# A change to a kernel

A Trainium2 kernel in raw Bass. Each change is traced through the code before it is run; then its result is given, and at the end why.

## The inputs

From the reference program:

~~~python
kernel_name = 'mk_adaln_d1_jaxref_r8_5e3a0b'
~~~

The reference program's inputs, by name, type and shape:

~~~text
L0_attn_x: float32 [4, 1024, 128]
L0_attn_W_q: float32 [128, 128]
L0_attn_W_k: float32 [128, 128]
L0_attn_W_v: float32 [128, 128]
L0_attn_W_o: float32 [128, 128]
L0_ffn_sg: float32 [352, 128]
L0_ffn_su: float32 [352, 128]
L0_ffn_sd: float32 [128, 352]
L0_ffn_rg: float32 [7, 352, 128]
L0_ffn_ru: float32 [7, 352, 128]
L0_ffn_rd: float32 [7, 128, 352]
L0_ffn_wr: float32 [7, 128]
L0_ffn_rb: float32 [7]
L0_c: float32 [4, 128]
L0_wmod: float32 [128, 768]
~~~

## The kernel

This version passes the check below. Parts that the changes do not touch are left out, as marked.

~~~python
from contextlib import ExitStack
import numpy as np
import concourse.bass as bass
from concourse import mybir
F32 = mybir.dt.float32
BF16 = mybir.dt.bfloat16
I32 = mybir.dt.int32
F32R = mybir.dt.float32r
ALU = mybir.AluOpType
ACT = mybir.ActivationFunctionType
AX = mybir.AxisListType
B, S, D = 4, 1024, 128
NH, DK = 16, 8
HQ = 4
NG = NH // HQ
NQ = B * NG
T = 128
TB = S // T
NT = B * TB
CH = 512
NP = 3
RUNS = ((0, NP), (0, 2), (0, 1))
KR = sum(b - a for a, b in RUNS) * DK
HG = 64
KS = HG - NP
HC = HQ // 2
VW = 32
NE, NI = 7, 352
EX = NE + 1
IC = [(0, 128), (128, 128), (256, 96)]
EPS = 1e-5
SCALE = float(DK) ** -0.5
LOW = -3.0e38
CG = CH // T
DW = CH // 2
KW = S + DW
TOP = 2
GRP = 2
GB = B // GRP
GT = NT // GRP
GC = GB * S // CH
NC = GRP * GC
STG = (TOP * GB * S + NE * (T - 1)) // T
ST = GRP * STG
RW = D + 2 * NE
SB = 4
SU = 3 * SB
CST, _at = {}, 0
for _name, _w in (("before", T), ("ones", T), ("steps", GT), ("tiles", STG), ("token", NT), ("pad", RW), ("spare", ST)):
# ... lines 50 to 57 stand in the diff
    [(3, 0, CH, True)],
    [(4, CH, T, True), (6, CH, 3 * T, True)],
    [(7, CH, CH, True)],
# ... lines 61 to 70 stand in the diff
    return [tuple(sorted(rows[k:k + 2])) for k in range(0, len(rows), 2)]
def whole_pieces(j, paired):
    masked = [("masked", 2 * j + g, tuple((q, k0, w) for q, k0, w, _ in bank))
              for bank in HEAD_BANKS if bank[0][3] for g in range(2)]
    return masked + [("plain", 2 * j + g, ((q, 0, CH),)) for q in range(CG, TB) if q not in paired for g in range(2)]
def left_pieces(j, paired):
    return [("left", 2 * j + g, rows) for rows in halves(paired) for g in range(2)]
def early_pieces(j, paired):
    inner, units, out = whole_pieces(j, paired), halves(paired), []
    for t, rows in enumerate(units):
        part = inner[len(inner) * t // len(units):len(inner) * (t + 1) // len(units)]
        out += [("diff", 2 * j + g, rows) for g in range(2)] + part[:2]
        out += [("left", 2 * j + g, rows) for g in range(2)] + part[2:]
    return out
def piece_cost(kind, what):
    return len(what) * (DW + 75) if kind == "left" else sum(w + 70 for _, _, w in what)
def quad_pieces(n):
    near = [(n + 1,) + x for x in left_pieces(0, PAIRED[0]) + whole_pieces(1, PAIRED[1]) + left_pieces(1, PAIRED[1])]
# ... lines 89 to 110 stand in the diff
        for u in units[1:]:
            order += [("turn", u), ("project", u - 1)]
        order.append(("project", units[-1]))
        first = 3 * SLOTS if n == NQ - 2 else 2
        plan += [(first + k * (NS * SLOTS - first - 2) // len(order), kind, n, None, u)
# ... lines 116 to 122 stand in the diff
        out += [e for e in plan if e[0] == x]
    return out
def first_pieces():
    out = [(None, kind, 0, h, what) for j in range(HC) for kind, h, what in early_pieces(j, range(CG, TB))]
    out.append((None, "shift", 0, None, None))
    early = early_pieces(0, PAIRED[0])
    return out + [(None, kind, 1, h, what) for kind, h, what in early if kind != "left"]
RING_PIECES, RING_AT = [], {}
for _n, _pieces in [("first", first_pieces())] + [(n, quad_pieces(n)) for n in range(NQ)] + [("last", [(None, "norm", NQ - 1, None, 1)])]:
    RING_AT[_n] = range(len(RING_PIECES), len(RING_PIECES) + len(_pieces))
    RING_PIECES += _pieces
RING_INDEX = {e[1:]: x for x, e in enumerate(RING_PIECES)}
BY_ACT = {kind: [x for x, e in enumerate(RING_PIECES) if e[1] == kind] for kind in ("shift", "diff")}
BY_DVE = [x for x, e in enumerate(RING_PIECES) if e[1] not in BY_ACT]
TAKEN = {x: t for which in (BY_DVE, *BY_ACT.values()) for t, x in enumerate(which)}
LEFT_OF = {(e[2], e[3], q): x for x, e in enumerate(RING_PIECES) if e[1] == "left" for q in e[4]}
ABOVE = [[(RING_PIECES[x][2], RING_PIECES[x][3], q) for q in RING_PIECES[x][4]] for x in BY_ACT["diff"]]
ABOVE += [[(n + ahead, 2 * j + g, q) for g in range(2)] for n in range(NQ) for _, (ahead, j, q) in sorted(DIFF_AT.items()) if n + ahead < NQ]
ABOVE_AT = {key: t for t, keys in enumerate(ABOVE) for key in keys}
SHIFT_STEP = {RING_PIECES[x][2]: RING_PIECES[x][0] // SLOTS for x in BY_ACT["shift"] if RING_PIECES[x][0] is not None}
LAST_MAX = {n: max(x for x, e in enumerate(RING_PIECES) if e[2] == n and e[3] is not None) for n in range(NQ)}
FIRST_MAX = {n: min(x for x, e in enumerate(RING_PIECES) if e[2] == n and e[3] is not None) for n in range(NQ)}
def adaln_block(nc, x_d, wq_d, wk_d, wv_d, wo_d, sw_g_d, sw_u_d, sw_d_d, wr_d, rb_d, c_d, wmod_d,
                cos_d, sin_d, eye_d, tri_d, cst_d, ones_d, out_d):
    qs_d = nc.dram_tensor("q_parts_scratch", [NQ, NP, DK * HQ, S], BF16, kind="Internal").ap()
    ks_d = nc.dram_tensor("k_parts_scratch", [NQ, NP, DK * HQ, KW], BF16, kind="Internal").ap()
    slot_d = nc.dram_tensor("slot_rows_scratch", [ST * T, RW], F32, kind="Internal").ap()
    y_d = nc.dram_tensor("routed_results_scratch", [TOP * B * S + ST * T, D], F32, kind="Internal").ap()
    ctx = ExitStack()
    with ctx:
# ... lines 153 to 182 left out
        oT = sb("oT", [D, 2, CH])
        wr = sb("wr", [D, NE])
        hT = sb("hT", [D, 2, CH])
        att = ExitStack()
        v_all = sb("v_all", [T, NQ, TB, HQ * DK], at=att)
        qa, ka = [None] * 3, [None] * 3
        for m in (1, 2, 0):
            qa[m] = sb(f"qa{m}", [128, HC * S], BF16, at=att)
            ka[m] = sb(f"ka{m}", [128, HC * KW], BF16, at=att)
        above = sb("above", [T, HQ, TB - CG, DW], at=att)
        kd = sb("kd", [128, 2, DW], at=att)
        sb("spare", [T, 12 * CH - T - HQ * (TB - CG) * DW - 2 * DW - 3 * HC * DW // 2], at=att)
        v4 = [sb(f"v4_{m}", [T, TB, HQ, VW], at=att) for m in range(3)]
        tri = sb("tri", [T, CH], at=att)
        rowmax = [sb(f"rowmax{m}", [T, HQ, TB], at=att) for m in range(3)]
        leftmax = [sb(f"leftmax{m}", [T, HQ, TB - CG], at=att) for m in range(3)]
        mparts = [sb(f"mparts{m}", [HQ * TB, NP, T], BF16, at=att) for m in range(3)]
        mrest = sb("mrest", [HQ * TB, T], at=att)
        mneg = sb("mneg", [HQ * TB, T], at=att)
        junk = sb("junk", [T, RING, CH], at=att)
        outT = sb("outT", [128, 2, CH], at=att)
        recip = sb("recip", [T, CG, HQ], at=att)
# ... lines 205 to 212 left out
        cos = sb("cos", [128, S], at=pre)
        sin = sb("sin", [128, S], at=pre)
        rot = sb("rot", [128, 2, 2, 2, CH], at=pre)
        qk_parts = sb("qk_parts", [128, 2, 2, NP, KW], BF16, at=pre)
        pre.close()
        probs = [sb(f"probs{m}", [T, HQ, CH], at=att) for m in range(4)]
# ... lines 219 to 221 left out
        wds = sb("wds", [128, len(IC), D], at=att)
        wds_gated = sb("wds_gated", [128, B, len(IC), D], at=att)
# ... lines 224 to 232 left out
        wd = sb("wd", [128, NE, len(IC), D], at=moe)
# ... lines 234 to 250 left out
        slot = sb("slot", [T, TOP, NT], I32, at=moe)
# ... lines 252 to 257 left out
        sgs = sb("sgs", [128, 3, CH], at=shared_only)
        hid = sb("hid", [128, 2, len(IC), CH], at=shared_only)
# ... lines 260 to 264 left out
        hidT = sb("hidT", [128, 2, len(IC), T], at=moe)
        y_s = sb("y_s", [T, SB, D], at=moe)
        ps = ctx.enter_context(nc.psum_tensor("ps", [128, 8, CH], F32))
# ... lines 268 to 291 left out
        s_seen_act, s_seen_pool, s_seen_dve = sem("s_seen_act"), sem("s_seen_pool"), sem("s_seen_dve")
# ... lines 293 to 305 left out
        s_qk_in = [sem(f"s_qk_in{m}") for m in range(3)]
# ... lines 307 to 320 left out
        s_scores = sem("s_scores")
        s_exp = sem("s_exp")
        s_mask = sem("s_mask")
        s_pv = sem("s_pv")
# ... lines 325 to 387 left out
        def quad(i, r):
            return 3 * i + r
# ... lines 390 to 395 left out
        def ring_taken(eng, x):
            if x >= 0:
                eng.wait_ge({"shift": s_shift_free, "diff": s_above}.get(RING_PIECES[x][1], s_ring_free), TAKEN[x] + 1)
# ... lines 399 to 405 left out
        def tile(i, r, lag):
            t = SU * i + (r - lag)
            if isinstance(t, int) and not 0 <= t < ST:
# ... lines 409 to 412 left out
        GROUPED = 7
# ... lines 414 to 417 left out
        def needs(eng, semaphore, value):
            if not (isinstance(value, int) and value <= 0):
                eng.wait_ge(semaphore, value)
        @block.sync
        def _(sp):
# ... lines 423 to 429 left out
            for m in range(3):
                for g in range(2):
                    sp.dma_start(ka[m][g * HG + KR:(g + 1) * HG, :], ones_d.bitcast(BF16)).then_inc(s_ones, 16)
                    sp.dma_start(qa[m][g * HG + KR:g * HG + KS, :], ones_d[0:KS - KR, 0:HC * S // 2].bitcast(BF16)).then_inc(s_ones, 16)
            def spill(b):
                for p, cut in enumerate((s_hi, s_mid, s_parts)):
                    for w, scr in enumerate((qs_d, ks_d)):
# ... lines 437 to 441 left out
                        sp.dma_start(dst, qk_parts[:, b % 2, w, p, 0:KW if w else S]).then_inc(s_spill[b % 2], 16)
            def load_quad(i, r):
                n, m = quad(i, r), r % 3
                q = qs_d[n].rearrange("p (d j g) s -> g (p d) j s", j=HC, g=2)
                k = ks_d[n].rearrange("p (d j g) s -> g (p d) j s", j=HC, g=2)
                for g in range(2):
                    at = g * HG
                    for first, stop in RUNS:
                        rows_in = (stop - first) * DK
                        q0, k0 = first * DK, (NP - stop) * DK
                        dst_q = qa[m][at:at + rows_in, :].rearrange("r (j s) -> r j s", j=HC)
                        dst_k = ka[m][at:at + rows_in, :].rearrange("r (j s) -> r j s", s=KW)
                        sp.dma_start(dst_q, q[g, q0:q0 + rows_in, :, :]).then_inc(s_qk_in[m], 16)
                        sp.dma_start(dst_k, k[g, k0:k0 + rows_in, :, :]).then_inc(s_qk_in[m], 16)
                        at += rows_in
            def load_shift(i, r):
                m = r % 3
                sp.wait_ge(s_mparts, quad(i, r) + 1)
                for g in range(2):
                    for p in range(NP):
                        row = g * HG + KS + p
                        sp.dma_start(qa[m][row:row + 1, :].rearrange("o (a t) -> o a t", t=T),
                                     mparts[m][g * HC * TB:(g + 1) * HC * TB, p, :]).then_inc(s_m_in[m], 16)
# ... lines 465 to 475 left out
            for c, (i0, w) in enumerate(IC):
                sp.dma_start(wds[0:w, c, :], sw_d_d[0, i0:i0 + w, :]).then_inc(s_wds, 16)
            def body(i, r):
                n = quad(i, r)
                if not (isinstance(i, int) and n + 2 >= NQ):
                    if not (isinstance(i, int) and n == 0):
                        sp.wait_ge(s_scores, n * (2 * NS))
                    load_quad(i, r + 2)
                if not (isinstance(i, int) and n + 1 >= NQ):
                    load_shift(i, r + 1)
                if isinstance(i, int) and n == NQ - 2:
                    pad0, _ = CST["pad"]
# ... lines 488 to 501 left out
            for c, (i0, w) in enumerate(IC):
# ... lines 503 to 524 left out
            yv = y_d[ST * T:ST * T + TOP * B * S, :].rearrange("(k t p) d -> k p t d", k=TOP, p=T)
# ... lines 526 to 544 left out
        def _(pool):
            for m in range(3):
                nc.gpsimd.memset(v4[m][:], 0.0).then_inc(s_vzero, 1)
            pool.wait_ge(s_vzero, 3)
            for m in range(3):
                nc.gpsimd.memset(v4[m][:, :, :, DK:DK + 1], 1.0).then_inc(s_vzero, 1)
            pool.wait_ge(s_vzero, 6)
            def values(i, r):
                m = r % 3
                nc.gpsimd.tensor_copy(v4[m][:, :, :, 0:DK],
                                      v_all[:, bass.ds(quad(i, r), 1), :, :].rearrange("p n k (h d) -> p (n k) h d", h=HQ)
                                      ).then_inc(s_v4, 1)
            for n in range(2 * B):
                b, cols = n // 2, slice(n % 2 * CH, (n % 2 + 1) * CH)
                if n % 2 == 0:
                    pool.wait_ge(s_sum, n * 2 + 2)
                    k_rows = rot[:, 0, 1, 0, :]
                    nc.gpsimd.tensor_tensor(kd[:, 0, :], k_rows[:, 0:DW], k_rows[:, DW:CH], ALU.subtract).then_inc(s_kd, 1)
                for w in range(2):
                    pool.wait_ge(s_mid, n * 2 + w + 1)
                    pool.sem_inc(s_seen_pool, 1)
                    nc.gpsimd.tensor_tensor(qk_parts[:, b % 2, w, 2, cols], rot[:, n % 2, w, 1, :], qk_parts[:, b % 2, w, 1, cols],
                                            ALU.subtract).then_inc(s_parts, 1)
                if n % 2 == 0:
                    pool.wait_ge(s_kd_hi, b + 1)
                    nc.gpsimd.tensor_tensor(kd[:, 1, :], kd[:, 0, :], qk_parts[:, b % 2, 1, 0, S:KW], ALU.subtract).then_inc(s_kd_rest, 1)
                else:
                    pool.wait_ge(s_kd_mid, b + 1)
                    nc.gpsimd.tensor_tensor(qk_parts[:, b % 2, 1, 2, S:KW], kd[:, 1, :], qk_parts[:, b % 2, 1, 1, S:KW],
# ... lines 574 to 576 left out
            def gates():
                pool.wait_ge(s_raw, 4)
                pool.wait_ge(s_in, 16 * 5)
                for k, g in enumerate((gate_a, gate_b)):
                    row = g[:].rearrange("p b d -> p (b d)")
                    sign, mag = gtmp[:, 0, :], gtmp[:, 1, :]
                    nc.gpsimd.tensor_scalar(sign, row, 0.0, 2.0, ALU.is_ge, ALU.mult).then_inc(s_gsign, 1)
# ... lines 584 to 586 left out
                    nc.gpsimd.tensor_tensor(mag, row, sign, ALU.mult).then_inc(s_gmag, 1)
                    pool.wait_ge(s_gmag, 2 * k + 1)
                    nc.gpsimd.tensor_scalar(mag, mag, 0.25, None, ALU.max).then_inc(s_gmag, 1)
                    pool.wait_ge(s_gmag, 2 * k + 2)
                    nc.gpsimd.tensor_tensor(row, sign, mag, ALU.mult).then_inc(s_gates, 1)
                    pool.wait_ge(s_gates, k + 1)
                nc.gpsimd.tensor_scalar(mod2_rows[:, 1, :, :], mod2_rows[:, 1, :, :], 1.0, None, ALU.add).then_inc(s_gates, 1)
                nc.gpsimd.tensor_tensor(wo_gated[:], wo[:].unsqueeze(1).to_broadcast((D, B, D)), gate_a[:], ALU.mult).then_inc(s_wo, 1)
                pool.wait_ge(s_gates, 3)
            def shared_weights(n):
                if n == 0:
                    pool.wait_ge(s_ws_hi, 1)
                    nc.gpsimd.tensor_tensor(ws_lo[:], w_raw[:, 0, :, :], ws_hi[:].bitcast(F32), ALU.subtract).then_inc(s_ws_lo, 1)
                else:
                    c, (i0, w) = n - 1, IC[n - 1]
                    pool.wait_ge(s_wds, 16 * len(IC))
                    nc.gpsimd.tensor_tensor(wds_gated[0:w, :, c, :], wds[0:w, c:c + 1, :].to_broadcast((w, B, D)),
                                            gate_b[0:w, :, :], ALU.mult).then_inc(s_wds_gated, 1)
            def shift_parts(n):
                part = [mparts[n % 3][:, p, :] for p in range(NP)]
                pool.wait_ge(s_shift_free, n + 1)
                nc.gpsimd.tensor_tensor(mrest[:], mneg[:], part[0], ALU.subtract).then_inc(s_mrest, 1)
                pool.wait_ge(s_mrest, n + 1)
                nc.gpsimd.tensor_copy(part[1], mrest[:]).then_inc(s_mid_part, 1)
                pool.wait_ge(s_mid_part, n + 1)
                nc.gpsimd.tensor_tensor(part[2], mrest[:], part[1], ALU.subtract).then_inc(s_mparts, 1)
                pool.wait_ge(s_mparts, n + 1)
            def body(i, r):
                n = quad(i, r)
                if not (isinstance(i, int) and n + 1 >= NQ):
# ... lines 617 to 634 stand in the diff
            def scatter(k, t):
                nc.gpsimd.indirect_dma_start(slot_d, bass.IndirectOffsetOnAxis(ap=slot[:, k, t:t + 1], axis=0),
                                             rows[:, t, :], None).then_inc(s_scatter[t // GT], 16)
            def modulate_rows(n):
                b, ts = n * CG // TB, slice(n * CG, (n + 1) * CG)
                pool.wait_ge(s_tp2, n + 1)
                pool.sem_inc(s_seen_pool, 1)
                nc.gpsimd.tensor_tensor(rows[:, ts, 0:D], rows[:, ts, 0:D],
                                        mod2_rows[:, 1, b:b + 1, :].to_broadcast((T, CG, D)), ALU.mult).then_inc(s_scaled, 1)
                pool.wait_ge(s_scaled, n + 1)
                pool.sem_inc(s_seen_pool, 1)
                nc.gpsimd.tensor_tensor(rows[:, ts, 0:D], rows[:, ts, 0:D],
                                        mod2_rows[:, 0, b:b + 1, :].to_broadcast((T, CG, D)), ALU.add).then_inc(s_rows, 1)
            for n in range(GC):
                modulate_rows(n)
            pool.wait_ge(s_rows, GC)
            pool.wait_ge(s_pad_out, 16)
            for k in range(TOP):
                pool.wait_ge(s_slot, k + 1)
                for t in range(GT):
                    scatter(k, t)
            pool.wait_ge(s_rows_second, NC - GC)
            def scatter_second(n):
                k, t = n // GT, GT + n % GT
                if n % GT == 0:
                    pool.wait_ge(s_slot, TOP + k + 1)
                scatter(k, t)
            ahead = 8
            for n in range(ahead):
                scatter_second(n)
            pool.wait_ge(s_expert, GRP)
            def slot_step(i, r):
# ... lines 667 to 677 left out
                if at:
# ... lines 679 to 681 left out
                    pool.sem_inc(s_seen_pool, 1)
# ... lines 683 to 686 left out
            for s in range(-2, 2 * SU):
                slot_step(0, s)
                if ahead + s + 2 < TOP * GT:
                    scatter_second(ahead + s + 2)
# ... lines 691 to 700 left out
        def _(act):
# ... lines 702 to 710 left out
            for g, ts in enumerate(FIRST_PART):
# ... lines 712 to 720 left out
            def modulate(n):
                b, u = n // 2, n % 2
                act.wait_ge(s_tp, n + 1)
                act.sem_inc(s_seen_act, 1)
                nc.scalar.activation(hT[:, u, :], ps[:, u, :], ACT.Identity, scale=mod1[:, 0, b:b + 1],
                                     bias=mod1[:, 1, b:b + 1]).then_inc(s_hT, 1)
            def project(n):
                b, u, cols = n // 2, n % 2, slice(n % 2 * CH, (n % 2 + 1) * CH)
# ... lines 729 to 731 left out
                if u == 1:
                    act.wait_ge(s_kd_rest, b + 1)
                    nc.scalar.activation(qk_parts[:, b % 2, 1, 1, S:KW], kd[:, 1, :], ACT.Copy).then_inc(s_kd_mid, 1)
# ... lines 735 to 737 left out
                if u == 0:
                    act.wait_ge(s_kd, b + 1)
                    nc.scalar.activation(qk_parts[:, b % 2, 1, 0, S:KW], kd[:, 0, :], ACT.Copy).then_inc(s_kd_hi, 1)
                act.wait_ge(s_v, n + 1)
                act.sem_inc(s_seen_act, 1)
# ... lines 743 to 748 left out
            for n in range(2 * B):
                if n + 3 < 2 * B:
                    normalise1(n + 3)
                project(n)
                if n + 2 < 2 * B:
                    modulate(n + 2)
            act.wait_ge(s_modps, 1)
            for bank, dst in enumerate((gate_a[:], gate_b[:], mod2_rows[:, 0, :, :], mod2_rows[:, 1, :, :])):
                nc.scalar.activation(dst, ps[:, bank, :].rearrange("p (b d) -> p b d", b=B), ACT.Copy).then_inc(s_raw, 1)
            def shift_out(n):
                x = RING_INDEX["shift", n, None, None]
                neg = ps[0:HQ * TB, ring_bank(x), 0:T]
                ring_written(act, x)
                if n:
                    act.wait_ge(s_mparts, n)
                nc.scalar.activation(mneg[:], neg, ACT.Copy, scale=-1.0)
                nc.scalar.activation(mparts[n % 3][:, 0, :], neg, ACT.Copy, scale=-1.0).then_inc(s_shift_free, 1)
            def room_above(keys):
                if keys[0][0]:
                    ring_taken(act, max(LEFT_OF[n - 1, h, q] for n, h, q in keys))
            def keep_above(x):
                _, _, n, h, rows = RING_PIECES[x]
                room_above(ABOVE[TAKEN[x]])
                ring_written(act, x)
                nc.scalar.activation(above[:, h, rows[0] - CG:rows[-1] - CG + 1, :],
                                     ps[:, ring_bank(x), 0:len(rows) * DW].rearrange("p (q w) -> p q w", w=DW), ACT.Relu).then_inc(s_above, 1)
            def keep_beside(n, s, p):
                ahead, j, q = DIFF_AT[s, p]
                if n + ahead < NQ:
                    room_above(ABOVE[ABOVE_AT[n + ahead, 2 * j, q]])
# ... lines 779 to 805 stand in the diff
                        nc.scalar.activation(ws_hi[:], w_raw[:, 0, :, :], ACT.Copy).then_inc(s_ws_hi, 1)
            for x in RING_AT["first"]:
                if RING_PIECES[x][1] == "diff":
                    keep_above(x)
                elif RING_PIECES[x][1] == "shift":
                    shift_out(0)
            quads(act, body)
            def deviation(g):
                ts = PART[g]
                act.wait_ge(s_var2, g + 1)
                nc.scalar.activation(rstd[:, ts], rstd[:, ts], ACT.Sqrt).then_inc(s_std2, 1)
            def normalise(n):
                act.wait_ge(s_rstd2, 1 if n * CG < PART[0].stop else 2)
                for t in range(n * CG, (n + 1) * CG):
                    last = nc.scalar.activation(rows[:, t, 0:D], xs[:, t, :], ACT.Identity, scale=rstd[:, t:t + 1],
                                                bias=nbias[:, t:t + 1])
                last.then_inc(s_xn2, 1)
            def modulate2(n):
                b, u = n * CG // TB, n % 2
                act.wait_ge(s_tp2, n + 1)
                needs(act, s_lg, n - 3)
                needs(act, s_split2, n - 3)
                act.sem_inc(s_seen_act, 1)
                nc.scalar.activation(turned(n), ps[:, TURN[u], :], ACT.Identity, scale=mod2[:, 0, b:b + 1],
                                     bias=mod2[:, 1, b:b + 1]).then_inc(s_hT2, 1)
                nc.scalar.activation(h2_hi[:, n * CH:(n + 1) * CH], ps[:, TURN[u], :], ACT.Identity,
                                     scale=mod2[:, 0, b:b + 1], bias=mod2[:, 1, b:b + 1]).then_inc(s_h2_hi, 1)
            def first_part(e):
                act.wait_ge(s_wraw[e % 2], 32 * (e // 2 + 1))
                nc.scalar.activation(w_hi[:, e, :, :], w_raw[:, e % 2, :, :], ACT.Copy).then_inc(s_whi, 1)
# ... lines 836 to 838 left out
            def silu(n):
                for c, (i0, w) in enumerate(IC):
                    g = n * len(IC) + c
                    act.wait_ge(s_gu, g + 1)
                    needs(act, s_hid, g - len(IC) + 1)
# ... lines 844 to 883 left out
            def slot_step(i, r):
                at = tile(i, r, -1)
                if at:
                    t, j, _ = at
# ... lines 888 to 892 left out
                if at:
                    t, j, _ = at
# ... lines 895 to 899 left out
                if at:
# ... lines 901 to 905 left out
                    act.sem_inc(s_seen_act, 1)
                    nc.scalar.activation(y_s[:, j, :], ps[:, 6, 0:D], ACT.Copy, scale=s_weight[:, bass.ds(t, 1)]).then_inc(s_y, 1)
                at = tile(i, r, 1)
                if at:
                    t, j, _ = at
# ... lines 911 to 914 left out
                    w = IC[2][1]
# ... lines 916 to 918 left out
        def _(dve):
# ... lines 920 to 925 left out
            dve.sem_inc(s_prod, 2)
            dve.sem_inc(s_hT, 2)
# ... lines 928 to 931 left out
            def variance(ts, done):
                m0, q0, m1, q1 = stats[:, ts, 1], stats[:, ts, 2], stats[:, ts, 4], stats[:, ts, 5]
                link(V.drain())
                V.tensor_tensor(part_a[:, ts], m0, m1, ALU.subtract)
                V.tensor_tensor(part_b[:, ts], q0, q1, ALU.add)
# ... lines 937 to 960 left out
            dve.sem_inc(s_mod, 1)
# ... lines 962 to 973 left out
            for n in range(2 * B):
                b, u, cols = n // 2, n % 2, slice(n % 2 * CH, (n % 2 + 1) * CH)
# ... lines 976 to 997 left out
            def masked_maxima(m, bank, h, parts):
                at = 0
                for q, k0, w in parts:
                    last = V.tensor_tensor_reduce(out=junk[:, bank - 5, at:at + w], in0=ps[:, bank, at:at + w],
                                                  in1=tri[:, CH - w:CH], scale=1.0, scalar=LOW, op0=ALU.add, op1=ALU.max,
# ... lines 1003 to 1008 left out
            def ring_item(x):
                _, kind, n, h, what = RING_PIECES[x]
# ... lines 1011 to 1014 left out
                if h is not None:
                    row = h % 2 * HC + h // 2
                    dve.sem_inc(s_seen_dve, 1)
                    if kind == "masked":
                        last = masked_maxima(m, bank, row, what)
                    elif kind == "left":
                        dve.wait_ge(s_above, max(ABOVE_AT[n, h, q] for q in what) + 1)
                        for k, q in enumerate(what):
                            cols = slice(k * DW, (k + 1) * DW)
# ... lines 1024 to 1040 left out
                elif kind == "norm":
# ... lines 1042 to 1044 left out
                    src = ps[:, bank, :].rearrange("p (j h w) -> p j h w", j=CG, h=HQ)
# ... lines 1046 to 1048 left out
                    V.tensor_tensor(dst.rearrange("p j n (h d) -> p (j n) h d", h=HQ), src[:, :, :, 0:DK],
                                    recip[:].unsqueeze(3).to_broadcast((T, CG, HQ, DK)), ALU.mult).then_inc(s_ring_free, 1)
                    dve.sem_inc(s_link, 1)
# ... lines 1052 to 1069 left out
            def second2(n):
                cols = slice(n * CH, (n + 1) * CH)
                dve.wait_ge(s_h2_hi, n + 1)
                dve.sem_inc(s_seen_dve, 1)
# ... lines 1074 to 1094 left out
            def ranks(g):
# ... lines 1096 to 1099 left out
                for j in range(NE):
# ... lines 1101 to 1103 left out
                    if j < NE - 1:
                        last = V.tensor_tensor(beats[:, :, j + 1:NE, j], pj.to_broadcast((T, GT, NE - 1 - j)),
                                               x[:, :, j + 1:NE], ALU.is_ge)
# ... lines 1107 to 1110 left out
            def weights(g):
# ... lines 1112 to 1116 left out
                V.scalar_tensor_tensor(rows[:, GTILES[g], D + NE:RW], rank[:], float(B * S),
                                       over(table("token")[:, GTILES[g]], NE), ALU.mult, ALU.add)
            def prefix(g):
                dve.wait_ge(s_prefix, g + 1)
                total = ps[:, GROUPED, GT * NE:2 * GT * NE].rearrange("p (t e) -> p t e", t=GT)
                V.tensor_copy(tot[:], total)
                link(V.tensor_copy(scan[:, 0, :, :], total))
# ... lines 1124 to 1130 left out
            def starts(g, incl):
# ... lines 1132 to 1141 left out
                end = tend[:, cur, :]
                link(V.tensor_tensor(tbase[:], end, tcount[:], ALU.subtract))
                link(V.tensor_scalar(tbase[:], tbase[:], float(T), float(g * STG * T), ALU.mult, ALU.add))
                return end
            def slots(g, incl):
# ... lines 1147 to 1151 left out
                for k in range(TOP):
# ... lines 1153 to 1155 left out
                    V.tensor_copy(slot[:, k, GTILES[g]], slot_f[:, k, :]).then_inc(s_slot, 1)
            def experts(g, end):
                link(V.tensor_tensor(passed[:], table("tiles", 1).unsqueeze(2).to_broadcast((1, STG, NE)),
                                     end[0:1, :].unsqueeze(1).to_broadcast((1, STG, NE)), ALU.is_ge))
                link(V.reduce_sum(expert_f[:], passed[:], AX.X))
                V.tensor_scalar(expert[:, g * STG:(g + 1) * STG], expert_f[:], float(NE - 1), None, ALU.min).then_inc(s_expert, 1)
            def modulate_rows(n):
                b, ts = n * CG // TB, chunk(n)
                dve.wait_ge(s_tp2, n + 1)
                dve.sem_inc(s_seen_dve, 1)
# ... lines 1166 to 1169 left out
            def hidden(n, c):
                g, (i0, w) = n * len(IC) + c, IC[c]
# ... lines 1172 to 1199 left out
            end = starts(0, incl)
            hidden(1, 0)
            slots(0, incl)
            hidden(1, 1)
            experts(0, end)
# ... lines 1205 to 1246 left out
            end = starts(1, incl)
            hidden(6, 2)
            shared_sum(5)
            slots(1, incl)
            hidden(7, 0)
            second_part(4)
            experts(1, end)
# ... lines 1254 to 1270 left out
            def slot_step(i, r):
                at = tile(i, r, -1)
                if at:
                    t, j, _ = at
# ... lines 1275 to 1278 left out
                if at:
                    t, j, _ = at
# ... lines 1281 to 1284 left out
                if isinstance(i, int) and first_combine <= r < first_combine + 3 * GC:
# ... lines 1286 to 1294 left out
        def _(pe):
            MM = nc.tensor.matmul
            pe.wait_ge(s_wmod, 16)
            pe.wait_ge(s_csilu, 1)
            for k, j in enumerate((0, 1, 3, 4)):
                last = MM(ps[:, 7, k * B:(k + 1) * B], wmod[:, j, :], c_s[:], start=True, stop=True)
# ... lines 1301 to 1312 left out
            for n in range(2 * B):
                u = n % 2
                pe.wait_ge(s_hT, n + 3)
                for w, mat in enumerate((wq, wk)):
                    pe.wait_ge(s_prod, n * 2 + w + 1)
                    for j in range(2):
                        last = MM(ps[:, 2 + 2 * w + j, :], mat[:, j, :], hT[:, u, :], start=True, stop=True)
# ... lines 1320 to 1324 left out
                for j in range(CG):
                    last = MM(ps[:, 6 + u, j * D:(j + 1) * D], hT[:, u, j * T:(j + 1) * T], wv[:], start=True, stop=True)
# ... lines 1327 to 1331 left out
            for bank, j in enumerate((2, 5, 3, 4)):
                for b in range(B):
                    last = MM(ps[:, bank, b * D:(b + 1) * D], c_b[:, b, :], wmod[:, j, :], start=True, stop=True)
            last.then_inc(s_modps, 1)
            def row_scores(m, bank, h, parts):
                g0, c0, d0 = h % 2 * HG, h // 2 * S, h // 2 * KW
                at = 0
                for q, k0, w in parts:
                    last = MM(ps[:, bank, at:at + w], qa[m][g0:g0 + KS, c0 + q * T:c0 + (q + 1) * T],
                              ka[m][g0:g0 + KS, d0 + k0:d0 + k0 + w], start=True, stop=True)
                    at += w
                return last
            def ring_write(x):
                _, kind, n, h, what = RING_PIECES[x]
                m, bank = n % 3, ring_bank(x)
                ring_taken(pe, x - RING)
                if h is not None:
                    if x == FIRST_MAX[n]:
                        pe.wait_ge(s_qk_in[m], (n // 3 + 1) * (2 * 2 * len(RUNS) * 16))
                    parts = what
                    if kind in ("diff", "left"):
                        parts = tuple((q, S if kind == "diff" else DW, DW) for q in what)
                    last = row_scores(m, bank, h, parts)
                elif kind == "turn":
                    b, u = what // 2, what % 2
                    for j in range(CG):
                        last = nc.tensor.transpose(ps[:, bank, j * T:(j + 1) * T], o_rows[:, u * CG + j, b, :], eye[:])
                elif kind == "project":
                    b, u = what // 2, what % 2
                    pe.wait_ge(s_wo, 1)
                    ring_taken(pe, RING_INDEX["turn", n, None, what])
                    for j in range(CG):
                        last = MM(ps[:, bank, j * D:(j + 1) * D], oT[:, u, j * T:(j + 1) * T], wo_gated[:, b, :],
                                  start=True, stop=True)
                elif kind == "shift":
                    pe.wait_ge(s_rowmax, n + 1)
                    last = nc.tensor.transpose(ps[0:HQ * TB, bank, 0:T],
                                               rowmax[m][:].rearrange("p h q -> p (h q)"), eye[:])
                else:
                    pe.wait_ge(s_outT, 2 * n + what + 1)
                    for j in range(CG):
                        last = nc.tensor.transpose(ps[:, bank, j * T:(j + 1) * T], outT[:, what, j * T:(j + 1) * T], eye[:])
                last.then_inc(s_ring, 1)
            pe.wait_ge(s_v_free, 2 * B)
            pe.wait_ge(s_ones, 16 * 3 * 2 * 2)
# ... lines 1377 to 1395 stand in the diff
                first = isinstance(i, int) and n == 0
                pe.wait_ge(s_m_in[m], (third(i, r) + 1) * (16 * 2 * NP))
                todo, group = list(RING_AT[n]), [None]
                def ring_entries(slot):
                    while todo and RING_PIECES[todo[0]][0] <= slot:
# ... lines 1401 to 1419 stand in the diff
                        last.then_inc(s_scores, 1)
                        ring_entries(s * SLOTS + pair)
                    if s >= 2:
                        values_product(i, r, s - 2)
                    elif not first:
                        values_product(i, r - 1, NS - 2 + s)
                    ring_entries(s * SLOTS + 2)
            pe.wait_ge(s_raw, 4)
            quads(pe, body)
            values_product(5, 0, NS - 2)
            values_product(5, 0, NS - 1)
            ring_write(RING_AT["last"][0])
            pe.wait_ge(s_ring_free, len(BY_DVE))
            b = B - 1
            for u in range(2):
                for j in range(CG):
                    last = nc.tensor.transpose(ps[:, u, j * T:(j + 1) * T],
                                               o_rows[:, u * CG + j, b, :], eye[:])
                last.then_inc(s_ot, 1)
            def turn_normalised(n):
                u = n % 2
                pe.wait_ge(s_xn2, n + 1)
                if n < 2:
                    pe.wait_ge(s_ring_free, len(BY_DVE))
                else:
                    pe.wait_ge(s_h2_hi, n - 1)
                    pe.wait_ge(s_lg_free, n - 1)
                for j in range(CG):
                    last = nc.tensor.transpose(ps[:, TURN[u], j * T:(j + 1) * T], rows[:, n * CG + j, 0:D], eye[:])
                last.then_inc(s_tp2, 1)
            def router(n):
                pe.wait_ge(s_h2_hi, n + 1)
                for j in range(CG):
                    last = MM(ps[:, TURN[n % 2], j * NE:(j + 1) * NE], turned(n)[:, j * T:(j + 1) * T], wr[:], start=True, stop=True)
                last.then_inc(s_lg, 1)
            def counts(g):
                pe.wait_ge(s_sel, g + 1)
                needs(pe, s_slot, TOP * g)
                for name, at in (("before", 0), ("ones", 1)):
                    c0, w = CST[name]
                    last = MM(ps[:, GROUPED, at * GT * NE:(at + 1) * GT * NE], cst[:, c0:c0 + w],
                              sel[:, GTILES[g], :].rearrange("p t e -> p (t e)"), start=True, stop=True)
                last.then_inc(s_prefix, 1)
            def gate_up(n, pieces=range(len(IC))):
                cols = slice(n * CH, (n + 1) * CH)
                for c in pieces:
                    i0, w = IC[c]
                    at = n * len(IC) + c
                    needs(pe, s_hid, at - 1)
                    pe.wait_ge(s_split2, n + 1)
                    for g in range(2):
                        trio = ((ws_hi, h2_hi[:, cols]), (ws_lo, h2_hi[:, cols]), (ws_hi, h2_lo[:, cols]))
                        for k, (wt, ht) in enumerate(trio):
                            last = MM(ps[0:w, 2 * (at % 2) + g, :], wt[:, g, i0:i0 + w], ht, start=(k == 0), stop=(k == 2))
                    last.then_inc(s_gu, 1)
            def down(n):
                pe.wait_ge(s_hid, (n + 1) * len(IC))
                needs(pe, s_shared, n)
                for j in range(CG):
                    for c, (i0, w) in enumerate(IC):
                        last = MM(ps[:, 4, j * D:(j + 1) * D], hid[0:w, n % 2, c, j * T:(j + 1) * T],
                                  wds_gated[0:w, n * CG // TB, c, :], start=(c == 0), stop=(c == len(IC) - 1))
                last.then_inc(s_dn, 1)
            turn_normalised(0)
            for u in range(2):
                pe.wait_ge(s_oT, u + 1)
                for j in range(CG):
                    last = MM(ps[:, 2 + u, j * D:(j + 1) * D], oT[:, u, j * T:(j + 1) * T], wo_gated[:, b, :], start=True, stop=True)
# ... lines 1488 to 1496 left out
            pe.wait_ge(s_wds_gated, len(IC))
# ... lines 1498 to 1526 left out
            pe.wait_ge(s_wd, 16 * len(IC))
# ... lines 1528 to 1530 left out
            def expert_of(i, t, r):
                if r in known and r >= 0 and known[r][0] is i:
# ... lines 1533 to 1537 left out
            def slot_step(i, r):
# ... lines 1539 to 1546 left out
                if at:
                    t, j, _ = at
                    t2 = j % 2
                    e = expert_of(i, t, r)
                    if isinstance(t, int) and t == ST - 1:
                        pe.wait_ge(s_h_lo, t + 1)
                    for k, (ht, wt) in enumerate(((h_hi, w_hi), (h_hi, w_lo), (h_lo, w_hi))):
                        for g in range(2):
                            last = MM(ps[:, 1 + 2 * t2 + g, 0:NI], ht[:, t2, :], wt[:, bass.ds(e, 1), g, :],
# ... lines 1556 to 1558 left out
                if at:
                    t, j, _ = at
# ... lines 1561 to 1564 left out
                    for c, (i0, w) in enumerate(IC):
                        last = MM(ps[:, 6, 0:D], hidT[0:w, t2, c, :], wd[0:w, bass.ds(e, 1), c, :],
                                  start=(c == 0), stop=(c == len(IC) - 1))
                    last.then_inc(s_sdn, 1)
                at = tile(i, r, 1)
                if at:
                    t, j, _ = at
                    t2 = j % 2
                    pe.wait_ge(s_shid, t + 1)
                    for c, (i0, w) in enumerate(IC):
# ... lines 1575 to 1578 left out
def kernel(L0_attn_x, L0_attn_W_q, L0_attn_W_k, L0_attn_W_v, L0_attn_W_o, L0_ffn_sg, L0_ffn_su, L0_ffn_sd,
# ... lines 1580 to 1582 left out
    def rows(w, swap):
        w = np.asarray(w).reshape(NG, HQ, DK, D)
# ... lines 1585 to 1590 left out
    ang = np.arange(S, dtype=np.float32)[:, None] * freq[None, :].astype(np.float32)
    dim = np.arange(D) // (HQ * NG)
    cos = np.cos(ang)[:, dim // 2].T
    sin = np.sin(ang)[:, dim // 2].T * np.where(dim % 2 == 0, -1.0, 1.0)[:, None]
    tri = np.zeros((T, CH), np.float32)
    tri[:, CH - T:] = np.where(np.arange(T)[None, :] > np.arange(T)[:, None], LOW, 0.0)
    cst = {"before": np.arange(T)[:, None] < np.arange(T)[None, :], "ones": np.ones((T, T)),
           "steps": np.tile(T * np.arange(GT), (T, 1)), "tiles": np.tile(np.arange(STG), (T, 1)),
# ... lines 1599 to 1604 left out
    vals = [
        np.asarray(L0_attn_x).reshape(B * S, D), both(L0_attn_W_q), both(L0_attn_W_k),
# ... lines 1607 to 1610 left out
        cos.astype(np.float32), sin.astype(np.float32), np.eye(128, dtype=np.float32), tri, cst,
        np.repeat(np.array([0] * (KS - KR) + [0x3F803F80] * NP, np.uint32)[:, None], HC * KW // 2, axis=1).view(np.float32),
# ... lines 1613 to 1615 left out
    for name, a in zip(_INS, vals):
        a = np.ascontiguousarray(a)
        arrays[f"in_{name}"] = a
        args.append(nc.dram_tensor(f"in_{name}", a.shape, mybir.dt.from_np(a.dtype), kind="ExternalInput").ap())
    out = nc.dram_tensor("out", (B * S, D), F32, kind="ExternalOutput").ap()
    adaln_block(nc, *args, out)
    r = run_bass_kernel_spmd(nc, [arrays], core_ids=[0])
    return r.results[0]["out"].reshape(B, S, D)
~~~

## The check

Each version is built for the chip and then run in the instruction-level simulator with its race detector on. The run must end, and the outputs must be finite and agree with the reference within bounds. A version can fail by a data race, a semaphore race, a deadlock, NaN or inf, wrong values, a read of memory that it has not written, or a refusal by the build. The simulator fills memory that was never written with NaN and refuses most reads of bytes that still belong to an earlier tile.

## Change 1, to the kernel above

~~~diff
--- before.py
+++ after.py
@@ -50,8 +50,19 @@
     CST[_name] = (_at, _w)
     _at += _w
 CSTW = _at
-STEPS = [(c, k, max(0, k - CG * c) * T) for c in range(S // CH) for k in range(CG * (c + 1))]
+def key_tile(c, k, at=None):
+    q0 = max(0, k - CG * c) * T
+    return c, k, q0, q0 if at is None else at
+STEPS = [[key_tile(0, 0)], [key_tile(0, 2)], [key_tile(0, 1), key_tile(0, 3, 0)],
+         [key_tile(1, 0)], [key_tile(1, 1)], [key_tile(1, 2)], [key_tile(1, 6)], [key_tile(1, 3)], [key_tile(1, 4)],
+         [key_tile(1, 5), key_tile(1, 7, 0)]]
 NS = len(STEPS)
+FROM = [min(at for _, _, _, at in tiles) for tiles in STEPS]
+UNTIL = [max(at + CH - q0 for _, _, q0, at in tiles) for tiles in STEPS]
+CHUNK_END = [sum(tiles[0][0] <= c for tiles in STEPS) for c in range(S // CH)]
+MASKED = [sum(k >= CG * c for tiles in STEPS[:s + 1] for c, k, _, _ in tiles) for s in range(NS)]
+assert sorted(t[:2] for tiles in STEPS for t in tiles) == [(c, k) for c in range(S // CH) for k in range(CG * (c + 1))]
+assert all(sum(CH - q0 for _, _, q0, _ in tiles) == UNTIL[s] - FROM[s] for s, tiles in enumerate(STEPS))
 HEAD_BANKS = [
     [(0, 0, T, True), (2, 0, 3 * T, True)],
     [(1, 0, 2 * T, True), (5, CH, 2 * T, True)],
@@ -61,10 +72,9 @@
 ] + [[(q, 0, CH, False)] for q in range(CG, TB)]
 assert TB == 2 * CG == 8 and sum(w for bank in HEAD_BANKS for _, _, w, _ in bank) == T * TB * (TB + 1) // 2
 SLOTS = 3
-STEP_COST = 60
 RING = 3
 PAIRED = ((7, 6), (7, 6))
-SPARE_BANKS = (tuple((s, p) for s in (NS - 2, NS - 1) for p in range(2)), tuple((s, p) for s in (CG - 2, CG - 1) for p in range(2)))
+SPARE_BANKS = [[(s, p) for s in range(NS) if STEPS[s][0][0] == 1 - j and FROM[s] >= DW for p in range(2)] for j in range(HC)]
 DIFF_AT = {at: (2 - j, j, q) for j in range(2) for at, q in zip(SPARE_BANKS[j], PAIRED[j])}
 def halves(rows):
     rows = sorted(rows, reverse=True)
@@ -89,22 +99,18 @@
     far = [(n + 2,) + x for x in whole_pieces(0, PAIRED[0])]
     whole = sum(piece_cost(k, w) for _, k, _, w in near + far)
     near, far = near if n + 1 < NQ else [], far if n + 2 < NQ else []
-    slots, total = [], 0
-    for s, (_, _, q0) in enumerate(STEPS):
-        for j in range(SLOTS):
-            total += STEP_COST + CH - q0
-            slots.append((total, s * SLOTS + j))
+    slots = [((x + 1) / (NS * SLOTS), x) for x in range(NS * SLOTS)]
     plan, at = [], 0
     for k, (group, kind, h, what) in enumerate(near + far):
-        slot = next((x for end, x in slots if at < end * whole / total), NS * SLOTS - 1)
+        slot = next((x for end, x in slots if at < end * whole), NS * SLOTS - 1)
         if kind == "left" and h >= 2:
-            slot = max(slot, CG * SLOTS)
-        if near and k == len(near) + min(3, len(far)):
+            slot = max(slot, (SPARE_BANKS[1][0][0] + 1) * SLOTS)
+        if near and k == len(near) + min(1, len(far)):
             plan.append((slot, "shift", n + 1, None, None))
         plan.append((slot, kind, group, h, what))
         at += piece_cost(kind, what)
     if near and not far:
-        plan.append((8 * SLOTS, "shift", n + 1, None, None))
+        plan.append((7 * SLOTS, "shift", n + 1, None, None))
     units = {NQ - 2: range(4), NQ - 1: range(4, 2 * (B - 1))}.get(n, ())
     if units:
         order = [("turn", units[0])]
@@ -116,7 +122,7 @@
                  for k, (kind, u) in enumerate(order)]
     out = []
     for x in range(NS * SLOTS):
-        if x == 3 * SLOTS and n:
+        if x == 4 * SLOTS and n:
             out.append((x, "norm", n - 1, None, 1))
         if x == 7 * SLOTS:
             out.append((x, "norm", n, None, 0))
@@ -617,18 +623,19 @@
                     if not (isinstance(i, int) and n == 0):
                         pool.wait_ge(s_pv, n * NS - (NS - 1))
                     values(i, r + 1)
-                for s, (c, k, q0) in enumerate(STEPS):
-                    if s == CG and 1 <= n <= 1 + len(IC):
+                for s, tiles in enumerate(STEPS):
+                    if s == CHUNK_END[0] and 1 <= n <= 1 + len(IC):
                         shared_weights(n - 1)
                     if n + 1 < NQ and s == SHIFT_STEP[n + 1]:
                         shift_parts(n + 1)
-                    if k < CG * c:
-                        continue
-                    pool.wait_ge(s_exp, n * (2 * NS) + 2 * (s + 1))
-                    pool.sem_inc(s_seen_pool, 1)
-                    p = probs[s % 4][:, :, 0:T]
-                    nc.gpsimd.affine_select(out=p, in_=p, compare_op=ALU.is_ge, fill=0.0, base=0,
-                                            pattern=[[0, HQ], [1, T]], channel_multiplier=-1).then_inc(s_mask, 1)
+                    for c, k, q0, at in tiles:
+                        if k < CG * c:
+                            continue
+                        pool.wait_ge(s_exp, n * (2 * NS) + 2 * (s + 1))
+                        pool.sem_inc(s_seen_pool, 1)
+                        p = probs[s % 4][:, :, at - FROM[s]:at - FROM[s] + T]
+                        nc.gpsimd.affine_select(out=p, in_=p, compare_op=ALU.is_ge, fill=0.0, base=0,
+                                                pattern=[[0, HQ], [1, T]], channel_multiplier=-1).then_inc(s_mask, 1)
             gates()
             shift_parts(0)
             quads(pool, body)
@@ -779,27 +786,27 @@
                     nc.scalar.activation(above[:, 2 * j:2 * j + 2, q - CG, :], ps[:, 2 * p:2 * p + 2, 0:DW], ACT.Relu).then_inc(s_above, 1)
             def copy_out(i, r, c):
                 n = quad(i, r)
-                act.wait_ge(s_pv, n * NS + CG + c * 2 * CG)
+                act.wait_ge(s_pv, n * NS + CHUNK_END[c])
                 if n:
                     ring_written(act, RING_INDEX["norm", n - 1, None, c])
                 nc.scalar.activation(outT[:, c, :], ps[:, 4, :], ACT.Copy).then_inc(s_outT, 1)
             def body(i, r):
                 n = quad(i, r)
                 first = isinstance(i, int) and n == 0
-                for s, (c, k, q0) in enumerate(STEPS):
+                for s in range(NS):
                     if not (first and s < 4):
                         act.wait_ge(s_pv, n * NS + s - 3)
                     for h in range(2):
                         act.wait_ge(s_scores, n * (2 * NS) + 2 * s + h + 1)
                         if (s, h) in DIFF_AT:
                             keep_beside(n, s, h)
-                        nc.scalar.activation(probs[s % 4][:, 2 * h:2 * h + 2, 0:CH - q0], ps[:, 2 * h:2 * h + 2, q0:CH],
+                        nc.scalar.activation(probs[s % 4][:, 2 * h:2 * h + 2, 0:UNTIL[s] - FROM[s]], ps[:, 2 * h:2 * h + 2, FROM[s]:UNTIL[s]],
                                              ACT.Exp, scale=SCALE).then_inc(s_exp, 1)
                     if n + 1 < NQ and s == SHIFT_STEP[n + 1]:
                         shift_out(n + 1)
                     if s == 1 and not first:
                         copy_out(i, r - 1, 1)
-                    if s == 5:
+                    if s == CHUNK_END[0] + 1:
                         copy_out(i, r, 0)
                     if s == 7 and first:
                         act.wait_ge(s_ws_in, 32)
@@ -1377,19 +1384,20 @@
             for x in RING_AT["first"]:
                 ring_write(x)
             def values_product(i, r, s):
-                c, k, q0 = STEPS[s]
-                n, m = quad(i, r), r % 3
+                n, m, c = quad(i, r), r % 3, STEPS[s][0][0]
                 pe.wait_ge(s_exp, n * (2 * NS) + 2 * s + 2)
-                if k >= CG * c:
-                    diag = s if c == 0 else s - NS + 2 * CG
-                    pe.wait_ge(s_mask, n * (2 * CG) + diag + 1)
+                if any(k >= CG * c for _, k, _, _ in STEPS[s]):
+                    pe.wait_ge(s_mask, n * (2 * CG) + MASKED[s])
                 if s == 0:
                     pe.wait_ge(s_v4, n + 1)
-                if k == 0 and not (isinstance(i, int) and n == 0 and c == 0):
+                begins, ends = s == 0 or s == CHUNK_END[0], s + 1 in CHUNK_END
+                if begins and not (isinstance(i, int) and n == 0 and c == 0):
                     pe.wait_ge(s_outT, 2 * n + c)
-                for h in range(HQ):
-                    last = MM(ps[VW * h:VW * (h + 1), 4, q0:CH], v4[m][:, k, h, :], probs[s % 4][:, h, 0:CH - q0],
-                              start=(k == 0), stop=(k == CG * (c + 1) - 1))
+                for _, k, q0, at in STEPS[s]:
+                    p0 = at - FROM[s]
+                    for h in range(HQ):
+                        last = MM(ps[VW * h:VW * (h + 1), 4, q0:CH], v4[m][:, k, h, :], probs[s % 4][:, h, p0:p0 + CH - q0],
+                                  start=begins, stop=ends and k == STEPS[s][-1][1])
                 last.then_inc(s_pv, 1)
             def body(i, r):
                 n, m = quad(i, r), r % 3
@@ -1401,19 +1409,21 @@
                         h = RING_PIECES[todo[0]][3]
                         ring_write(todo.pop(0))
                         group[0] = h % 2 if h is not None else None
-                for s, (c, kb, q0) in enumerate(STEPS):
+                for s, tiles in enumerate(STEPS):
                     for pair in range(HC):
                         if not (first and s == 0):
                             pe.wait_ge(s_exp, n * (2 * NS) + 2 * s + pair - 1)
-                        for g in ((1, 0) if group[0] == 0 else (0, 1)):
-                            at = pair * S
-                            last = MM(ps[:, 2 * pair + g, q0:CH],
-                                      ka[m][g * HG:(g + 1) * HG, pair * KW + kb * T:pair * KW + (kb + 1) * T],
-                                      qa[m][g * HG:(g + 1) * HG, at + c * CH + q0:at + (c + 1) * CH], start=True, stop=True)
-                            group[0] = g
+                        order = (1, 0) if group[0] == 0 else (0, 1)
+                        for c, kb, q0, at in tiles:
+                            for g in order:
+                                last = MM(ps[:, 2 * pair + g, at:at + CH - q0],
+                                          ka[m][g * HG:(g + 1) * HG, pair * KW + kb * T:pair * KW + (kb + 1) * T],
+                                          qa[m][g * HG:(g + 1) * HG, pair * S + c * CH + q0:pair * S + (c + 1) * CH], start=True, stop=True)
+                        group[0] = order[1]
                         ahead, j, q = DIFF_AT.get((s, pair), (NQ, 0, 0))
                         if n + ahead < NQ:
                             far = (n + ahead) % 3
+                            pe.wait_ge(s_qk_in[far], ((n + ahead) // 3 + 1) * (2 * 2 * len(RUNS) * 16))
                             for g in (1 - group[0], group[0]):
                                 last = MM(ps[:, 2 * pair + g, 0:DW], qa[far][g * HG:g * HG + KS, j * S + q * T:j * S + (q + 1) * T],
                                           ka[far][g * HG:g * HG + KS, j * KW + S:j * KW + KW], start=True, stop=True)
~~~

### Trace

**Step 1. The hunks, in order.**
- Hunk 1: `STEPS` becomes 10 lists of key tiles instead of 12 tuples. `FROM`, `UNTIL`, `CHUNK_END`, `MASKED` and two asserts are new. `NS` goes from 12 to 10.
- Hunk 2: `SPARE_BANKS` is computed from `FROM`, which moves `DIFF_AT`. `STEP_COST` is removed.
- Hunk 3: `quad_pieces` gets equal slots, and the shift and left placements move.
- Hunk 4: norm of the previous quad moves to slot 12.
- Hunk 5 (Pool): one mask per key tile, on `probs[s % 4]` at a column offset, with `s_exp` and `s_mask`.
- Hunk 6 (ACT): `copy_out` waits, the exp column range in banks 0-3, and the step at which `copy_out` of chunk 0 runs.
- Hunk 7 (PE): `values_product`, touching bank 4, `probs`, `s_mask` and `s_outT`.
- Hunk 8 (PE): scores over several tiles, plus a new wait on `s_qk_in[far]`.

**Step 2. The tables by hand.** Chunk 0: step 0 is k=0 (columns 0-512), step 1 is k=2 (256-512), step 2 is k=1 at 128-512 plus k=3 at 0-128. Chunk 1: steps 3, 4, 5 are k=0, 1, 2; step 6 is k=6 (256-512); steps 7, 8 are k=3, 4; step 9 is k=5 (128-512) plus k=7 (0-128). `FROM` is 256 at steps 1 and 6 and 0 elsewhere, and `UNTIL` is always 512. `CHUNK_END` = [3, 10]. `MASKED` = 1, 2, 4, 4, 4, 4, 5, 5, 6, 8. The asserts hold: step 2 sums 384+128=512, and all 12 (c, k) pairs occur once.

**Step 3. Spare banks.** For j=0 the chunk-1 step with `FROM >= DW` is step 6; for j=1 it is step 1. `DIFF_AT` is (6,0)→(2,0,7), (6,1)→(2,0,6), (1,0)→(1,1,7), (1,1)→(1,1,6). Columns 0-256 of those banks are free. `ABOVE` is built with `sorted(DIFF_AT.items())`, which matches ACT's order of steps 1 then 6. Can step 6 read `qa[far]` before its load? The added `pe.wait_ge(s_qk_in[far], ...)` covers it. SP issues `load_quad(i, r + 2)` after `s_scores` reaches 20n, which quad n-1 supplies, so there is no cycle.

**Step 4. Does the shift placement deadlock?** Near costs 4·662+6240+2328=11216 over 18 pieces and far costs 8568, so a slot is worth about 659. The shift comes after one far piece, at cost 11868, which gives slot 17 (step 5, the third slot). ACT's `shift_out` runs after the exps of step 5, whose scores PE has already issued. The ring entry three later starts at cost 13172, slot 19 (step 6), so its `ring_taken` wait can be met. Lefts with h >= 2 start no earlier than slot 6, after the diffs of step 1. No cycle appears here.

**Step 5. Masks.** Step 2 masks columns 128-256 (k=1) and 0-128 (k=3), each the diagonal tile of its key, and the two are disjoint. PE waits for `n * 8 + MASKED[s]`, for example 4 at step 2 and 8 at step 9, which agrees with Pool's increments.

**Step 6. Accumulation in bank 4.** `begins` holds at steps 0 and 3, which are single tiles with q0=0, so the flagged matmul covers all 512 columns of each 32-partition head strip. Later tiles add into `q0:CH`. The PSUM page of the Trainium skill says a first matmul clears the written bits over the whole bank in its quadrants; only the opening tile does that here. Sound.

**Step 7. Scores.** In step 2 the two tiles of one g go to the same bank `2 * pair + g`, and each is `start=True` on its own columns. Clearing bits leaves data in place, so k=1's columns survive k=3. Each bank is always written from one row group. The reuse wait `n * (2 * NS) + 2 * s + pair - 1` counts the exp of step s-1 for that pair. Closed.

**Step 8. `copy_out`.** Chunk 0 is copied at ACT step 4 after `s_pv` reaches 10n+3. PE issues the product of step 2 during its step 4, and the product of step 3 then waits for `s_outT` 2n+1. Chunk 1 of the previous quad is copied at step 1 on `s_pv` 10n. Norm at slots 12 and 21 follows both copies. Consistent.

**Step 9. Reuse of `probs`.** ACT writes `probs[s % 4][:, 2 * h:2 * h + 2, ...]` after `act.wait_ge(s_pv, n * NS + s - 3)`, and PE reads `probs[s % 4]`. Within a quad, step s waits for the product of step s-4, the previous user of that buffer. Example: step 7 waits for 10n+4, which covers step 3, and both use `probs[3]`. Does it also hold across quads? With 12 steps the index kept rotating, because 12 is a multiple of 4. Ten is not.

Quad 0: step 8 writes `probs[0]` and step 9 writes `probs[1]`. Quad 1, step 0 writes `probs[0]` again. Its wait is 10+0-3 = 7, which means the products of steps 0-6 of quad 0. The product of step 8 is number 9. Step 1 of quad 1 writes `probs[1]` after a wait for 8, while the product of step 9 is number 10.

**Step 10. Does anything else order that pair?** In quad 1, PE issues the scores of step 0 pair 0 and then pair 1 (which waits only for `s_exp` 20, the end of quad 0). Only then does `elif not first: values_product(i, r - 1, NS - 2 + s)` read `probs[0]` for step 8. ACT's exp for (0, 0) needs `s_scores` 21, incremented by pair 0, which precedes that product. So the write to heads 0-1 of `probs[0]` is released while the reading matmuls are still ahead in PE's queue. ACT's `copy_out`, which would wait for `s_pv` 10n, comes only at s == 1 after both exps of that step. `keep_beside` adds a wait on `above`, not on `probs`. The product's wait on `s_exp` 20 is already met and does not hold ACT. Nothing printed closes the gap.

The consequence is an unordered write by ScalarE and read by TensorE of the same SBUF bytes. Quad 0's step 8 product would likely use quad 1's probabilities as well, giving wrong values if the run went on.

**Step 11. Remaining places.** `values` on Pool waits for `s_pv` 10n-9, past all of quad n-2, so `v4` is safe. `shared_weights` at step 3 and the `ws_hi` conversion at step 7 still lie below 10 steps. Operand kinds are unchanged, so no build refusal is visible.

**Step 12. Weighing.** The tables, masks, accumulation and ring hold together. The fault is `probs[s % 4]` with `NS` = 10: at the first quad boundary the exp overwrites a buffer two products too early. The detector should meet this unordered pair on any schedule, before any comparison of outputs. The forecast is a data race, with wrong values second.

Verdict before the run: it fails with a data race (chance of passing: 3 in 100).

### Result

The version failed with a data race.

~~~text
RaceCondition: Single-core race (core 0)
WRITE(probs0) without proper synchronization with prior op READ(probs0) which is PE instruction #359, but this WRITE is only synchronized with PE instructions through #352.
Prior Instruction I-9741 :  PE Matmult wait:S[s_mask]>=6 out=[dt.float32@ps_set+2048:[[4096, 32], [1, 512]]] in=[dt.float32@probs0_set:[[2048, 128], [1, 512]], dt.float32@v4_0_set+512:[[1024, 128], [1, 32]]] start_tensor_calc=False stop_tensor_calc=False tile_size=(128, 32) tile_position=(0, 0) 
Current Instruction I-3752 : ACT Activation wait:S[s_scores]>=21 out=[dt.float32@probs0_set:[[2048, 128], [1, 1024]]] in=[dt.float32@ps_set:[[4096, 128], [1, 1024]], 0, 0.3535533905932738, 0] func=ActivationFunctionType.Exp  update:S[s_exp]++1
~~~

## Trying a fix

Steps 9 and 10 found it: the `s_scores` 21 write is quad 1's step 0 exp, and the `s_mask` 6 read is quad 0's step 8 product of `probs0`. The repair tried here makes steps 0 and 1 wait for products two steps back, keeping ten steps.

~~~diff
--- before.py
+++ after.py
@@ -796,5 +796,5 @@
                 for s in range(NS):
                     if not (first and s < 4):
-                        act.wait_ge(s_pv, n * NS + s - 3)
+                        act.wait_ge(s_pv, n * NS + (s - 1 if s < 2 else s - 3))
                     for h in range(2):
                         act.wait_ge(s_scores, n * (2 * NS) + 2 * s + h + 1)
~~~

Steps 0 and 1 of a later quad now wait for 10n-1 and 10n, the products of steps 8 and 9. Steps 2 and 3 reuse buffers from steps 6 and 7, already covered. PE issues those products after the scores of the same step, needing only the preceding step's exps, so no cycle appears. A second fault hidden by the first, perhaps in ring order or left-out lines, remains the main risk; passing is more likely. Chance of passing: 78 in 100.

The patched version passed the check.

The pass confirms that the two longer waits close the race in the simulator; the patched version was not run on a chip. It cures the fault: each write now follows the last product that read its buffer. Given up is the overlap of step 0's exps with the previous quad's step 8 product, and of step 1's exps with its step 9 product; in the changed version that overlap was the race itself. The forecast's "needing only the preceding step's exps" is false: those products also wait for `s_mask`. The run ended all the same, so that wait closes no cycle.

## Why change 1 failed

The rule that decides it comes from the code: ACT's write must be ordered, by its `s_pv` wait or by another, after the last product that read the buffer it overwrites. The `s_pv` wait counts across quads, while `probs[s % 4]` restarts with each quad. Before the change the two agreed because `NS` was a multiple of 4.

A chip could be harmed (not run): the architecture page of the Trainium skill calls unsynced concurrent access to the same memory a real hazard, and the exp may replace probabilities that the product still has to read.

The trace in hindsight. The forecast was right, by the right cause. Step 9 decided it, and step 10 showed that nothing else orders the pair. Recounted: `MASKED`, the costs 11216, 8568 and 11868, slots 17 and 19, and the `s_pv` counts hold. One sentence of step 10 is false: the product of quad 0's step 8 waits for `s_exp` 18 (2 * 8 + 2), not 20. That wait is already met too, because the pair 1 scores before it wait for 20, so the conclusion stands. Step 1's "one mask per key tile" holds for the diagonal tiles only: Pool skips the others by `if k < CG * c`. The patched version keeps the ring plan, spare banks, score waits and mask counts, so its pass settles in the simulator the doubts of steps 3 to 8 and 11. Step 10's wrong probabilities were not run. The trace named no separate second fault, and the pass showed none. Steps 4 and 8 lean on ring helpers such as `ring_written` whose bodies are left out.

To carry over. When a change alters the number of steps per outer round, check every buffer index taken modulo the buffer count within the round against waits counted across rounds: unless the new count is a multiple of the buffer count, the index restarts out of step with the count, and at the first steps of a round the wait may stop short of the last reader. Here it does so at steps 0 and 1; at steps 2 and 3 it covers more than is needed.
